# A change to a kernel

A Trainium2 kernel in raw Bass. Each change is traced through the code before it is run; then its result is given, and at the end why.

## The inputs

The reference program's inputs, by name, type and shape:

~~~text
x: float32 [64, 32, 512]
ctx_512: float32 [64, 257, 256]
L0_xattn_Wq: float32 [512, 512]
L0_xattn_Wkv: float32 [1024, 256]
L0_xattn_Wo: float32 [512, 512]
L0_attn_wq: float32 [512, 512]
L0_attn_w_down: float32 [512, 256]
L0_attn_wk_up: float32 [256, 512]
L0_attn_wv_up: float32 [256, 512]
L0_attn_wo: float32 [512, 512]
L0_ffn_Wr: float32 [512, 8]
L0_ffn_W1: float32 [8, 512, 768]
L0_ffn_W2: float32 [8, 768, 512]
L0_ffn_W3: float32 [8, 512, 768]
~~~

## The kernel

This version passes the check below. Parts that the changes do not touch are left out, as marked.

~~~python
from contextlib import ExitStack
import numpy as np
import concourse.bass as bass
from concourse import mybir
from concourse.alu_op_type import AluOpType as ALU
F32 = mybir.dt.float32
F32R = mybir.dt.float32r
I32 = mybir.dt.int32
U32 = mybir.dt.uint32
ACT = mybir.ActivationFunctionType
AX_X = mybir.AxisListType.X
P = 128
# ... lines 13 to 58 left out
def cross_attention(nc, x_in, ctx_in, Wq, Wkv, Wo, x_res, ident, quad_mask, vlast_dram, ahead,
# ... lines 60 to 65 left out
    NQ = C // P
    HD = 32
    BT = P // HD
    CH = 2
# ... lines 70 to 73 left out
    with ExitStack() as ctx:
        def sb(name, shape, dt=F32):
            return ctx.enter_context(nc.sbuf_tensor(name, shape, dt))
        def sem(name):
            return ctx.enter_context(nc.semaphore(name))
# ... lines 79 to 98 left out
        def statistics(dve, i):
# ... lines 100 to 104 left out
            dve.tensor_scalar(mv[:, 1:2], mv[:, 1:2], EPS, None, ALU.add).then_inc(v_ln, 1)
# ... lines 106 to 115 left out
        with ExitStack() as setup:
            def sbs(name, shape, dt=F32):
                return setup.enter_context(nc.sbuf_tensor(name, shape, dt))
# ... lines 119 to 138 left out
            n_split = sum(1 for j in jobs if j[2][1] is not None)
            with nc.Block() as block:
# ... lines 141 to 188 left out
                def _(act):
                    for n, (_load, blocks, (hi, _lo), width) in enumerate(jobs):
                        act.wait_ge(turned, n + 1)
                        act.copy(hi, psum[n % 6][:, 0:len(blocks) * width]).then_inc(hi_done, 1)
                    act.wait_ge(turned, len(jobs) + 1)
                    act.copy(Kl_hi[:].rearrange("p m b -> p (m b)"), psum[6][:, 0:NQ * B]).then_inc(hi_done, 1)
                    act.wait_ge(turned, len(jobs) + 2)
                    act.copy(vl_hi[:], psum[7][0:B, :]).then_inc(hi_done, 1)
# ... lines 197 to 242 left out
        with nc.Block() as block:
# ... lines 244 to 263 left out
            def transpose_z(pe, s, i, j):
                pe.wait_ge(z_got[j], 16 * i + 16)
                for k in range(KL):
                    for c in range(CH):
                        at = (k * CH + c) * P
                        mm = pe.transpose(bank_misc[:, at:at + P], z_in[:, j, c, k * P:(k + 1) * P], ident[:])
# ... lines 270 to 381 left out
            def own_heads(eng, i, j, hhs, done, pe_first):
                for hh in hhs:
                    r = slice(hh * HD, (hh + 1) * HD)
                    src = bank_o[r, :].rearrange("p (m q) -> p m q", m=NQ)[:, :, hh * HD:(hh + 1) * HD]
                    dst = OT[r, :, j * HD:(j + 1) * HD]
                    op = eng.copy(dst, src) if pe_first else eng.tensor_copy(dst, src)
                op.then_inc(done, 1)
            @block.scalar
            def _(act):
                def z_hi(s):
                    act.wait_ge(pe_T, s + 1)
                    act.copy(zT_hi[:].rearrange("p k c q -> p (k c q)"), bank_misc[:]).then_inc(a_T, 1)
                def x_out(i):
                    act.wait_ge(pe_X, i + 1)
                    act.copy(xnT[:].rearrange("p k q -> p (k q)"), bank_misc[:]).then_inc(a_X, 1)
# ... lines 397 to 400 left out
                def spread_hi(i):
                    act.wait_ge(a_Q, i + 1)
                    need(act, pe_S, 4 * BT * i)
                    for hh in range(4):
                        r = slice(hh * HD, (hh + 1) * HD)
                        op = act.copy(Q_hi[r, :, :, r], Qp[r, :].rearrange("p (m b t) -> p m b t", m=NQ, b=BT))
                    op.then_inc(a_Qh, 1)
                def pt_out(s):
                    act.wait_ge(pe_PT, 2 * s + 2)
                    act.copy(PT[:, 1].rearrange("p m q -> p (m q)"), bank_pt[1][:]).then_inc(a_PT, 1)
                    act.wait_ge(pe_PL, s + 1)
                    need(act, g_PL, s)
                    act.copy(pl_parts[:], bank_o[0:LAST_ROWS, 0:P]).then_inc(a_PL, 1)
                def ot_hi(i):
                    act.wait_ge(a_O, BT * i + BT)
                    act.wait_ge(v_O, BT * i + BT)
                    act.copy(OT_hi[:], OT[:]).then_inc(a_OT, 1)
# ... lines 418 to 426 left out
                def body(i, first, last):
                    for j in range(BT):
                        s = BT * i + j
                        some = not (first and j == 0)
                        for h in range(2):
                            act.wait_ge(pe_K, 2 * s + h + 1)
                            act.copy(K_hi[:, 2 * h:2 * h + 2, 0:LAST],
# ... lines 434 to 438 left out
                        for c in range(CH):
                            act.wait_ge(pe_V, 2 * s + c + 1)
                            act.copy(V[:, j % 2, c, :], bank_kv[c][:]).then_inc(a_V, 1)
# ... lines 442 to 464 left out
            def _(dve):
# ... lines 466 to 470 left out
                def spread_lo(i):
                    dve.wait_ge(a_Qh, i + 1)
                    for hh in range(4):
                        r = slice(hh * HD, (hh + 1) * HD)
# ... lines 475 to 477 left out
                def pt_out(s, i, j):
# ... lines 479 to 484 left out
                    low = slice(LO_ROW, LAST_ROWS)
# ... lines 486 to 495 left out
                def add_residual(i):
                    dve.wait_ge(pe_OP, i + 1)
                    dve.tensor_tensor(x_res[:, i, :], bank_misc[:], x_res[:, i, :], ALU.add).then_inc(v_OP, 1)
# ... lines 499 to 501 left out
                def body(i, first, last):
                    for j in range(BT):
# ... lines 504 to 521 left out
                        for m in range(NQ):
# ... lines 523 to 525 left out
                            dve.tensor_reduce(nmax[:, m:m + 1], bank_s[m][:, 0:NK], AX_X, ALU.max,
# ... lines 527 to 575 left out
    def done(self, op, name):
        assert self.names[self.next] == name, (name, self.names[self.next])
        self.next = (self.next + 1) % len(self.names)
        return op.then_inc(self.sem, 1)
    def wait(self, eng, i, name):
        need(eng, self.sem, len(self.names) * i + self.names.index(name) + 1)
def statistics(dve, steps, i, suffix, x, st6, mv, waiter):
    dve.memset(waiter[:], 0.0)
    steps.done(dve.bn_stats(st6[:], x), "stats" + suffix)
    steps.wait(dve, i, "stats" + suffix)
    dve.memset(waiter[:], 0.0)
    steps.done(dve.bn_aggr(mv[:], st6[:]), "aggr" + suffix)
    steps.wait(dve, i, "aggr" + suffix)
    steps.done(dve.tensor_scalar(mv[:, 1:2], mv[:, 1:2], EPS, None, ALU.add), "eps" + suffix)
def normalise(dve, steps, pool_steps, i, suffix, x, mv, rstd, out):
    pool_steps.wait(dve, i, "rstd" + suffix)
    steps.done(dve.tensor_scalar(out[:], x, mv[:, 0:1], rstd[:], ALU.subtract, ALU.mult), "xn" + suffix)
class SelfAttentionWeights:
    def __init__(self, nc, ctx, wq, w_down, wk_up, wv_up, wo, Wr, rope):
        def sb(name, shape):
            return ctx.enter_context(nc.sbuf_tensor(name, shape, F32))
        def rows(name, w):
            return sb(name, [P, w.shape[0] // P, w.shape[1]])
        self.q, self.down, self.k, self.v, self.o = (rows(*a) for a in (
            ("sa_wq", wq), ("sa_down", w_down), ("sa_wk", wk_up), ("sa_wv", wv_up), ("sa_wo", wo)))
        self.router = rows("sa_wr", Wr)
        self.rope = sb("rope_t", [P, 2, rope.shape[1] // 2])
        self.got = ctx.enter_context(nc.semaphore("sa_w_got"))
        self.loads = [(dst, src.rearrange("(k p) c -> p k c", p=P)) for dst, src in (
            (self.q, wq), (self.down, w_down), (self.k, wk_up), (self.v, wv_up), (self.o, wo), (self.router, Wr))]
        self.loads.append((self.rope, rope.rearrange("p (a d) -> p a d", a=2)))
    def load(self, sp):
        for dst, src in self.loads:
            sp.dma_start(dst[:], src).then_inc(self.got, 16)
    def wait(self, eng):
        eng.wait_ge(self.got, 16 * len(self.loads))
def self_attention_and_routing(nc, w, zeroed, ahead, finish, x_res, ident, xs_dram,
                               gate_w, row_all, pick_all, count, region, Tlen):
    n_tile, C = x_res.shape[1], x_res.shape[2]
    E = w.router.shape[2]
    L = w.down.shape[2]
    KC, KL, NQ, HD, BT = C // P, L // P, C // P, 32, P // Tlen
    NH = C // HD
    SCALE = HD ** -0.5
    assert HD == Tlen
    with ExitStack() as ctx:
        def sb(name, shape, dt=F32):
            return ctx.enter_context(nc.sbuf_tensor(name, shape, dt))
        def steps(name, names):
            return Steps(ctx.enter_context(nc.semaphore(name)), names)
        Wdown, Wg, rope_t = w.down, w.router, w.rope
        Wq_hi, Wq_lo = sb("sa_wq_hi", [P, KC, C], F32R), sb("sa_wq_lo", [P, KC, C], F32R)
        Wk_hi, Wk_lo = sb("sa_wk_hi", [P, KL, C], F32R), sb("sa_wk_lo", [P, KL, C], F32R)
        Wv_hi, Wv_lo = sb("sa_wv_hi", [P, KL, C], F32R), sb("sa_wv_lo", [P, KL, C], F32R)
        Wo_hi, Wo_lo = sb("sa_wo_hi", [P, KC, C], F32R), sb("sa_wo_lo", [P, KC, C], F32R)
        split_weights = [(w.k, Wk_hi, Wk_lo), (w.q, Wq_hi, Wq_lo), (w.v, Wv_hi, Wv_lo), (w.o, Wo_hi, Wo_lo)]
        below = sb("below", [P, P])
        ones = sb("ones", [P, P])
        rank8 = sb("rank8", [P, E])
        start8 = sb("start8", [P, E])
        mhalf = sb("sa_mhalf", [P, 1])
        xn, xnT = sb("sa_xn", [P, C]), sb("sa_xnT", [P, KC, P])
        xT_hi, xT_lo = sb("sa_xT_hi", [P, KC, P], F32R), sb("sa_xT_lo", [P, KC, P], F32R)
        latT_hi, latT_lo = sb("latT_hi", [P, KL, P], F32R), sb("latT_lo", [P, KL, P], F32R)
        qraw, kraw = sb("qraw", [P, C]), sb("kraw", [P, C])
        part_cos, part_sin = sb("part_cos", [P, C]), sb("part_sin", [P, C])
        qr, kr = sb("qr", [P, C]), sb("kr", [P, C])
        Vt = sb("Vt", [P, C])
        Qd = sb("Qd", [P, NQ, BT, P])
        KT = sb("sa_KT", [P, NQ, P])
        Ex, Pm = sb("Ex", [P, NQ * BT, Tlen]), sb("Pm", [P, NQ, P])
        mx, sm, ri = sb("mx", [P, NQ * BT]), sb("sm", [P, NQ * BT]), sb("ri", [P, NQ * BT])
        PTd = sb("PTd", [P, NQ, BT, P])
        OT_hi, OT_lo = sb("sa_OT_hi", [P, NQ, P], F32R), sb("sa_OT_lo", [P, NQ, P], F32R)
        xn2, xn2T = sb("xn2", [P, C]), sb("xn2T", [P, KC, P])
        st6, mv, rstd = sb("sa_st6", [P, 6]), sb("sa_mv", [P, 2]), sb("sa_rstd", [P, 1])
        st6b, mvb, rstdb = sb("sb_st6", [P, 6]), sb("sb_mv", [P, 2]), sb("sb_rstd", [P, 1])
        waiter, carrier = sb("sa_waiter", [P, 1]), sb("sa_carrier", [P, 1])
        lg, cand = sb("lg", [P, E]), sb("cand", [P, E])
        oh = sb("oh", [P, 2, E])
        best, top = sb("best", [P, 2]), sb("top", [P, 2])
        both, dest = sb("both", [P, E]), sb("dest", [P, E])
        prod, posf = sb("prod", [P, 2, E]), sb("posf", [P, 2])
        idx = sb("idx", [P, 2], U32)
        dl, ex = sb("dl", [P, 1]), sb("ex", [P, 2])
        bank = [ctx.enter_context(nc.psum_tensor(f"sa_bank{i}", [P, 512], F32)) for i in range(8)]
        c_set = ctx.enter_context(nc.semaphore("sa_c_set"))
        w_hi, w_lo = ctx.enter_context(nc.semaphore("sa_w_hi")), ctx.enter_context(nc.semaphore("sa_w_lo"))
        sent = ctx.enter_context(nc.semaphore("rows_sent"))
        pX, aX, vX = steps("pX", "XT"), steps("aX", "xnT hi"), steps("vX", "lo")
# ... lines 666 to 675 stand in the diff
        def has(i, k):
            return not isinstance(i, int) or i + k < n_tile
        def tiles(eng, body):
            for i in range(2):
                body(i)
            with eng.Fori(2, n_tile - 2) as i:
                body(i)
            for i in range(n_tile - 2, n_tile):
                body(i)
        bank_pv = [bank[b] for b in (6, 7, 4, 5)]
        def flat(t):
            return t[:].rearrange("p k c -> p (k c)")
        with nc.Block() as block:
            @block.sync
            def _(sp):
                ahead(sp)
            @block.tensor
            def _(pe):
                def A_turn(i):
                    vL.wait(pe, i, "xn")
                    aX.wait(pe, i - 1, "xnT")
                    aD.wait(pe, i - 3, "xt2")
                    for k in range(KC):
                        mm = pe.transpose(bank[0][:, k * P:(k + 1) * P], xn[:, k * P:(k + 1) * P], ident[:])
                    pX.done(mm, "XT")
                def A_q(i, half):
                    if half == 0:
                        aX.wait(pe, i, "hi")
                        vX.wait(pe, i, "lo")
                        vC.wait(pe, i - 2, "add")
                    for k in range(half * KC // 2, (half + 1) * KC // 2):
                        mm = product(pe, bank[1][:], (xT_hi[:, k, :], xT_lo[:, k, :]), (Wq_hi[:, k, :], Wq_lo[:, k, :]),
                                     k == 0, k == KC - 1)
                    if half == 1:
                        pA.done(mm, "Q")
                def A_lat(i):
                    aX.wait(pe, i, "xnT")
                    aA.wait(pe, i - 1, "kraw")
                    vD.wait(pe, i - 3, "cnt")
                    for m in range(KL):
                        for k in range(KC):
                            mm = pe.matmul(bank[2][:, m * P:(m + 1) * P], Wdown[:, k, m * P:(m + 1) * P],
                                           xnT[:, k, :], start=(k == 0), stop=(k == KC - 1))
                    pA.done(mm, "lat")
                def A_up(i, b, hi, lo, name):
                    for k in range(KL):
                        mm = product(pe, bank[b][:], (latT_hi[:, k, :], latT_lo[:, k, :]), (hi[:, k, :], lo[:, k, :]),
                                     k == 0, k == KL - 1)
                    pA.done(mm, name)
                def A_k(i):
                    aA.wait(pe, i, "latT")
                    vA.wait(pe, i, "latT")
                    A_up(i, 2, Wk_hi, Wk_lo, "K")
                def A_v(i):
                    aV.wait(pe, i - 1, "V")
                    vD.wait(pe, i - 2, "lg")
                    A_up(i, 3, Wv_hi, Wv_lo, "V")
                def C_turn(i):
                    vD.wait(pe, i, "xn2")
                    if has(i, 2):
                        aX.wait(pe, i + 2, "xnT")
                    for k in range(KC):
                        mm = pe.transpose(bank[0][:, k * P:(k + 1) * P], xn2[:, k * P:(k + 1) * P], ident[:])
                    pD.done(mm, "XT2")
                def C_gate(i):
                    aD.wait(pe, i, "xt2")
                    if has(i, 1):
                        aV.wait(pe, i + 1, "V")
                    for k in range(KC):
                        mm = pe.matmul(bank[3][:, 0:E], xn2T[:, k, :], Wg[:, k, :], start=(k == 0), stop=(k == KC - 1))
                    pD.done(mm, "G")
                def C_rank(i):
                    if has(i, 2):
                        aA.wait(pe, i + 2, "kraw")
                    vD.wait(pe, i, "both")
                    pe.matmul(bank[2][:, 0:E], below[:], both[:], start=True, stop=True)
                    pD.done(pe.matmul(bank[2][:, E:2 * E], ones[:], both[:], start=True, stop=True), "R")
                A_turn(0)
                A_lat(0)
                A_turn(1)
                pe.wait_ge(w_lo, 1)
                A_k(0)
                pe.wait_ge(w_lo, 2)
                A_q(0, 0)
                A_q(0, 1)
                pe.wait_ge(w_lo, 3)
                A_v(0)
                def body(i):
                    behind = not (isinstance(i, int) and i == 0)
                    gA.wait(pe, i, "qr")
                    vC.wait(pe, i - 1, "ov2")
                    for m in range(NQ):
                        mm = pe.transpose(bank[4][:, m * P:(m + 1) * P], qr[:, m * P:(m + 1) * P], ident[:])
                    pB.done(mm, "QT")
                    gA.wait(pe, i, "kr")
                    vC.wait(pe, i - 1, "ov3")
                    for m in range(NQ):
                        mm = pe.transpose(bank[5][:, m * P:(m + 1) * P], kr[:, m * P:(m + 1) * P], ident[:])
# ... lines 774 to 783 stand in the diff
                                           KT[:, m, b * Tlen:(b + 1) * Tlen], start=True, stop=True)
                    pB.done(mm, "S")
                    if behind:
                        C_turn(i - 1)
                    if has(i, 1):
                        A_lat(i + 1)
                    if behind:
                        C_gate(i - 1)
                    if has(i, 2):
                        A_turn(i + 2)
                    if has(i, 1):
                        A_k(i + 1)
                    vB.wait(pe, i, "prob")
                    for m in range(NQ):
                        mm = pe.transpose(bank[5][:, m * P:(m + 1) * P], Pm[:, m, :], ident[:])
                    pC.done(mm, "PT")
# ... lines 800 to 808 stand in the diff
                        pC.done(mm, f"PV{m}")
                    if has(i, 1):
                        A_v(i + 1)
                    if behind:
                        C_rank(i - 1)
                    vC.wait(pe, i, "ov3")
                    if has(i, 1):
                        aA.wait(pe, i + 1, "qraw")
                    if isinstance(i, int) and i == 0:
                        pe.wait_ge(w_lo, 4)
                    for m in range(NQ):
                        mm = product(pe, bank[1][:], (OT_hi[:, m, :], OT_lo[:, m, :]), (Wo_hi[:, m, :], Wo_lo[:, m, :]),
                                     m == 0, m == NQ - 1)
                    pO.done(mm, "OP")
                tiles(pe, body)
                C_turn(n_tile - 1)
                C_gate(n_tile - 1)
                C_rank(n_tile - 1)
            def own(copy, dst, src, parts):
                for q in parts:
# ... lines 829 to 840 stand in the diff
                return bank_pv[m][rows[q], :].rearrange("p (b q) -> p b q", b=BT)[:, :, rows[q]]
            @block.scalar
            def _(act):
                def out(b, n=C):
                    return bank[b][:, 0:n].rearrange("p (k q) -> p k q", q=P)
                def weights_hi(n):
                    raw, hi, _lo = split_weights[n]
                    act.copy(flat(hi), flat(raw)).then_inc(w_hi, 1)
                def A_xnT(i):
                    pX.wait(act, i, "XT")
                    pA.wait(act, i - 1, "lat")
                    vX.wait(act, i - 1, "lo")
                    aX.done(act.copy(xnT[:], out(0)), "xnT")
                def A_hi(i):
                    aX.wait(act, i, "xnT")
                    pA.wait(act, i - 1, "Q")
                    aX.done(act.copy(xT_hi[:], xnT[:]), "hi")
                def A_qraw(i):
                    pA.wait(act, i, "Q")
                    gA.wait(act, i - 1, "q2")
                    aA.done(act.copy(qraw[:], bank[1][:]), "qraw")
                def A_lat(i):
                    pA.wait(act, i, "lat")
                    pA.wait(act, i - 1, "V")
                    aA.done(act.copy(latT_hi[:], out(2, L)), "latT")
                def A_kraw(i):
                    pA.wait(act, i, "K")
                    gA.wait(act, i - 1, "k2")
                    aA.done(act.copy(kraw[:], bank[2][:]), "kraw")
                def A_v(i):
                    pA.wait(act, i, "V")
                    pC.wait(act, i - 1, "PV3")
                    aV.done(act.copy(Vt[:], bank[3][:]), "V")
                def D_turn(i):
                    pD.wait(act, i, "XT2")
                    aD.done(act.copy(xn2T[:], out(0)), "xt2")
                def D_weight(i):
                    vD.wait(act, i, "dl")
                    aD.done(act.activation(ex[:, 0:1], dl[:], ACT.Exp), "ew")
                w.wait(act)
                A_xnT(0)
                weights_hi(0)
                A_lat(0)
                A_hi(0)
                weights_hi(1)
                A_xnT(1)
                A_kraw(0)
                weights_hi(2)
                A_qraw(0)
                A_v(0)
                A_hi(1)
                weights_hi(3)
                act.wait_ge(c_set, 8)
# ... lines 894 to 902 stand in the diff
                    aB.done(act.activation(Ex[:], Ex[:], ACT.Exp, scale=SCALE), "exp")
                    if has(i, 1):
                        A_lat(i + 1)
                    if has(i, 2):
                        A_xnT(i + 2)
# ... lines 908 to 914 stand in the diff
                        pC.wait(act, i, f"PV{m}")
                        if m == 0:
                            pO.wait(act, i - 1, "OP")
                        for half in range(2):
                            aC.done(own(act.copy, lambda q: head_out(OT_hi, m, q), lambda q: head_in(m, q),
                                        (2 * half, 2 * half + 1)), f"ov{m}" if half else f"half{m}")
                        if m == 1 and behind:
                            D_weight(i - 1)
                    if has(i, 2):
                        A_hi(i + 2)
                    if has(i, 1):
                        A_v(i + 1)
                tiles(act, body)
                D_turn(n_tile - 1)
                D_weight(n_tile - 1)
            @block.vector
            def _(dve):
                def weights_lo(n):
                    raw, hi, lo = split_weights[n]
                    dve.wait_ge(w_hi, n + 1)
                    dve.tensor_tensor(flat(lo), flat(raw), flat(hi).bitcast(F32), ALU.subtract).then_inc(w_lo, 1)
                def A_stats(i):
                    statistics(dve, vL, i, "", x_res[:, i, :], st6, mv, waiter)
                def A_norm(i):
                    pX.wait(dve, i - 1, "XT")
                    normalise(dve, vL, gL, i, "", x_res[:, i, :], mv, rstd, xn)
                def A_lat(i):
                    aA.wait(dve, i, "latT")
                    vA.done(dve.tensor_tensor(latT_lo[:], bank[2][:, 0:L].rearrange("p (k q) -> p k q", q=P),
                                              latT_hi[:].bitcast(F32), ALU.subtract), "latT")
                def A_lo(i):
                    aX.wait(dve, i, "hi")
                    vX.done(dve.tensor_tensor(xT_lo[:], xnT[:], xT_hi[:].bitcast(F32), ALU.subtract), "lo")
                def D_stats(i):
                    statistics(dve, vD, i, "2", x_res[:, i, :], st6b, mvb, waiter)
                def D_norm(i):
                    need(dve, sent, 32 * i)
                    normalise(dve, vD, gD, i, "2", x_res[:, i, :], mvb, rstdb, xn2)
                def D_choose(i):
                    pD.wait(dve, i, "G")
                    vD.done(dve.tensor_copy(lg[:], bank[3][:, 0:E]), "lg")
                    for n in range(2):
                        vD.wait(dve, i, "less" if n else "lg")
                        vD.done(dve.tensor_reduce(top[:, n:n + 1], lg[:], AX_X, ALU.max), f"top{n}")
                        vD.wait(dve, i, f"top{n}")
                        vD.done(dve.scalar_tensor_tensor(cand[:], lg[:], top[:, n:n + 1], rank8[:],
                                                         ALU.is_equal, ALU.mult), f"eq{n}")
                        vD.wait(dve, i, f"eq{n}")
                        vD.done(dve.tensor_reduce(best[:, n:n + 1], cand[:], AX_X, ALU.max), f"best{n}")
                        vD.wait(dve, i, f"best{n}")
                        vD.done(dve.tensor_scalar(oh[:, n, :], rank8[:], best[:, n:n + 1], None, ALU.is_equal), f"oh{n}")
                        vD.wait(dve, i, f"oh{n}")
                        if n == 0:
                            vD.done(dve.scalar_tensor_tensor(lg[:], oh[:, 0, :], -3e38, lg[:], ALU.mult, ALU.add), "less")
                    vD.done(dve.tensor_tensor(both[:], oh[:, 0, :], oh[:, 1, :], ALU.add), "both")
                    vD.done(dve.tensor_tensor(dl[:], top[:, 1:2], top[:, 0:1], ALU.subtract), "dl")
                def D_place(i):
                    aD.wait(dve, i, "ew")
                    vD.done(dve.tensor_scalar(ex[:, 1:2], ex[:, 0:1], 1.0, None, ALU.add), "e1")
                    vD.wait(dve, i, "e1")
                    vD.done(dve.reciprocal(gate_w[:, i, 0:1], ex[:, 1:2]), "w0")
                    vD.wait(dve, i, "w0")
                    vD.done(dve.tensor_tensor(gate_w[:, i, 1:2], ex[:, 0:1], gate_w[:, i, 0:1], ALU.mult), "w1")
                    pD.wait(dve, i, "R")
                    vD.done(dve.tensor_tensor(dest[:], bank[2][:, 0:E], count[:], ALU.add), "dest")
                    vD.wait(dve, i, "dest")
                    vD.done(dve.tensor_tensor(prod[:], oh[:], dest[:].unsqueeze(1).to_broadcast([P, 2, E]), ALU.mult), "prod")
                    vD.wait(dve, i, "prod")
                    vD.done(dve.tensor_reduce(posf[:], prod[:], AX_X, ALU.add), "pos")
                    vD.wait(dve, i, "pos")
                    need(dve, sent, 32 * i)
                    dve.tensor_copy(row_all[:, i, :], posf[:])
                    dve.tensor_copy(pick_all[:, i, :], oh[:].rearrange("p n e -> p (n e)"))
                    vD.done(dve.tensor_copy(idx[:], posf[:]), "idx")
                    vD.done(dve.tensor_tensor(count[:], bank[2][:, E:2 * E], count[:], ALU.add), "cnt")
                    vD.wait(dve, i, "cnt")
                A_stats(0)
                A_norm(0)
                w.wait(dve)
                A_stats(1)
                A_norm(1)
                weights_lo(0)
                A_lat(0)
                A_lo(0)
                weights_lo(1)
                weights_lo(2)
                A_lo(1)
                weights_lo(3)
                dve.wait_ge(c_set, 8)
# ... lines 1004 to 1010 stand in the diff
                        A_stats(i + 2)
                    if behind:
                        D_norm(i - 1)
                    pB.wait(dve, i, "S")
                    group = "p (g k) -> p g k"
                    vB.done(dve.tensor_reduce(mx[:], bank[4][:].rearrange(group, k=Tlen), AX_X, ALU.max), "mx")
                    vB.wait(dve, i, "mx")
                    vB.wait(dve, i - 1, "prob")
                    vB.done(dve.tensor_tensor(Ex[:], bank[4][:].rearrange(group, k=Tlen),
                                              mx[:].unsqueeze(2).to_broadcast([P, NQ * BT, Tlen]), ALU.subtract), "sub")
                    if has(i, 2):
                        A_norm(i + 2)
                    aB.wait(dve, i, "exp")
                    vB.done(dve.tensor_reduce(sm[:], Ex[:], AX_X, ALU.add), "sum")
                    if has(i, 1):
                        A_lat(i + 1)
                    vB.wait(dve, i, "sum")
                    vB.done(dve.reciprocal(ri[:], sm[:]), "rec")
                    vB.wait(dve, i, "rec")
# ... lines 1030 to 1036 stand in the diff
                        for q in range(4):
                            if q % 2 == 0:
                                aC.wait(dve, i, f"ov{m}" if q else f"half{m}")
                            op = dve.tensor_tensor(head_out(OT_lo, m, q), head_in(m, q), head_out(OT_hi, m, q).bitcast(F32),
                                                   ALU.subtract)
                        vC.done(op, f"ov{m}")
                    if behind:
                        D_place(i - 1)
                    if has(i, 2):
                        A_lo(i + 2)
                    pO.wait(dve, i, "OP")
                    vC.done(dve.tensor_tensor(x_res[:, i, :], bank[1][:], x_res[:, i, :], ALU.add), "add")
                    vC.wait(dve, i, "add")
                tiles(dve, body)
                D_stats(n_tile - 1)
                D_norm(n_tile - 1)
                D_choose(n_tile - 1)
                D_place(n_tile - 1)
                finish(dve)
            @block.gpsimd
            def _(pool):
                pool.memset(mhalf[:], -0.5).then_inc(c_set, 1)
                pool.memset(ones[:], 1.0).then_inc(c_set, 1)
                pool.wait_ge(c_set, 2)
                def power(steps_in, steps_out, i, suffix, mv_, rstd_):
                    steps_in.wait(pool, i, "eps" + suffix)
                    steps_in.wait(pool, i - 1, "xn" + suffix)
                    steps_out.done(pool.tensor_tensor(rstd_[:], mv_[:, 1:2], mhalf[:], ALU.pow), "rstd" + suffix)
                def rotate(i, name, src, out, out_name, used):
                    aA.wait(pool, i, name + "raw")
                    if name == "k":
                        gA.wait(pool, i - 1, "qr")
                    else:
                        gA.wait(pool, i, "kr")
                    heads = "p (h d) -> p h d"
                    gA.done(pool.tensor_tensor(part_cos[:].rearrange(heads, h=NH), src[:].rearrange(heads, h=NH),
                                               rope_t[:, 0, :].unsqueeze(1).to_broadcast([P, NH, HD]), ALU.mult), name + "1")
                    pair = "p (h f e) -> p h f e"
                    for e in range(2):
                        op = pool.tensor_tensor(
                            part_sin[:].rearrange(pair, h=NH, e=2)[:, :, :, e],
                            src[:].rearrange(pair, h=NH, e=2)[:, :, :, 1 - e],
                            rope_t[:, 1, :].rearrange("p (f e) -> p f e", e=2)[:, :, e].unsqueeze(1)
                            .to_broadcast([P, NH, HD // 2]), ALU.mult)
                    gA.done(op, name + "2")
                    gA.wait(pool, i, name + "2")
                    pB.wait(pool, i - 1, used)
                    gA.done(pool.tensor_tensor(out[:], part_cos[:], part_sin[:], ALU.add), out_name)
                def send(i):
                    vD.wait(pool, i, "idx")
                    pool.tensor_tensor(carrier[:], mhalf[:], mhalf[:], ALU.add)
                    for n in range(2):
                        pool.indirect_dma_start(xs_dram, bass.IndirectOffsetOnAxis(ap=idx[:, n:n + 1], axis=0),
                                                xn2[:], None).then_inc(sent, 16)
                power(vL, gL, 0, "", mv, rstd)
                power(vL, gL, 1, "", mv, rstd)
                pool.memset(Qd[:], 0.0).then_inc(c_set, 1)
                pool.memset(PTd[:], 0.0).then_inc(c_set, 1)
                pool.iota(rank8[:], pattern=[[-1, E]], base=E, channel_multiplier=0,
                          allow_small_or_imprecise_dtypes=True).then_inc(c_set, 1)
                pool.iota(start8[:], pattern=[[region, E]], base=0, channel_multiplier=0,
                          allow_small_or_imprecise_dtypes=True).then_inc(c_set, 1)
                pool.wait_ge(c_set, 6)
                pool.tensor_copy(count[:], start8[:]).then_inc(c_set, 1)
                pool.affine_select(out=below[:], in_=ones[:], compare_op=ALU.is_ge, fill=0.0, base=-1,
                                   pattern=[[1, P]], channel_multiplier=-1).then_inc(c_set, 1)
                w.wait(pool)
                zeroed(pool)
                rotate(0, "k", kraw, kr, "kr", "KT")
                rotate(0, "q", qraw, qr, "qr", "QT")
                pool.wait_ge(c_set, 8)
                def body(i):
# ... lines 1109 to 1112 left out
                    if has(i, 1):
                        rotate(i + 1, "k", kraw, kr, "kr", "KT")
                        rotate(i + 1, "q", qraw, qr, "qr", "QT")
# ... lines 1116 to 1121 left out
class TileTable:
    def __init__(self, nc, ctx, E, n_tile, n_work, rows, region, most, cols):
        def sb(name, shape, dt=F32):
            return ctx.enter_context(nc.sbuf_tensor(name, shape, dt))
        self.E, self.n_work, self.rows, self.region = E, n_work, rows, region
        self.n_step = n_step = most // rows
# ... lines 1128 to 1136 left out
    def constants(self, pool):
# ... lines 1138 to 1140 left out
        pool.iota(self.level[:], pattern=[[self.rows, self.n_step]], base=0, channel_multiplier=0, **imprecise).then_inc(cs, 1)
# ... lines 1142 to 1146 left out
    def scratch(self, nc, ctx, n_pick):
        def sb(name, shape):
            return ctx.enter_context(nc.sbuf_tensor(name, shape, F32))
# ... lines 1150 to 1161 left out
    def fill(self, dve, count):
# ... lines 1163 to 1175 left out
        chain(dve.tensor_reduce(n_t[:], cmp[:], AX_X, ALU.add))
        chain(dve.tensor_scalar(n_t[:, 0:1], n_t[:, 0:1], 1.0, None, ALU.max))
        chain(dve.tensor_tensor(trip[:], each_e(n_t, E), self.upto[:], ALU.mult))
        chain(dve.tensor_reduce(incl[:], trip[:], AX_X, ALU.add))
        chain(dve.tensor_tensor(past[:], each_e(incl, n_work),
                                ks[:].unsqueeze(2).to_broadcast([P, n_work, E]), ALU.is_le))
        chain(dve.tensor_reduce(ek[:], past[:], AX_X, ALU.add))
        chain(dve.tensor_tensor(pastv[:], past[:], each_e(incl, n_work), ALU.mult))
        chain(dve.tensor_reduce(first[:], pastv[:], AX_X, ALU.max))
# ... lines 1185 to 1187 left out
        chain(dve.tensor_scalar(d1[:], d2[:], float(self.rows), None, ALU.mult))
        chain(dve.scalar_tensor_tensor(d3[:], ek[:], float(self.region), d1[:], ALU.mult, ALU.add))
# ... lines 1190 to 1192 left out
    def find_rows(self, dve, row_all, pick_all, gate_w):
# ... lines 1194 to 1198 left out
        chain(dve.tensor_scalar(shift[:], shift[:], float(self.rows), None, ALU.mult))
# ... lines 1200 to 1202 left out
        chain(dve.tensor_reduce(move[:], moved[:], AX_X, ALU.add))
        chain(dve.tensor_tensor(posf[:].rearrange("p i n -> p (i n)"),
                                row_all[:].rearrange("p i n -> p (i n)"), move[:], ALU.add))
# ... lines 1206 to 1209 left out
        for late in range(2):
            for n in range(2):
                chain(dve.tensor_tensor(share[:, :, n], gate_w[:, :, n], less[:, :, n ^ late], ALU.mult))
            chain(dve.tensor_reduce(self.weight[late][:], share[:], AX_X, ALU.add))
class WeightSlot:
# ... lines 1215 to 1219 left out
    def load(self, sp, W1, W3, W2, e):
        cols = slice(self.c * self.pair * P, (self.c + 1) * self.pair * P)
# ... lines 1222 to 1225 left out
def experts(nc, W1, W3, W2, xs_dram, ys_dram, tiles, find_rows, x_res, first_slot, n_work, rows, ident):
# ... lines 1227 to 1232 left out
    CH = rows // P
    W = PAIR * P
    n_rows = xs_dram.shape[0]
    with ExitStack() as ctx:
        def sb(name, shape, dt=F32):
            return ctx.enter_context(nc.sbuf_tensor(name, shape, dt))
        def steps(name, names):
            return Steps(ctx.enter_context(nc.semaphore(name)), names)
# ... lines 1241 to 1244 left out
        xT_hi, xT_lo = sb("xT_hi", [P, KC, rows], F32R), sb("xT_lo", [P, KC, rows], F32R)
        sl, af = sb("sl", [P, 2, rows]), sb("af", [P, 2, rows])
        a_hi, a_lo = sb("a_hi", [P, 2, rows], F32R), sb("a_lo", [P, 2, rows], F32R)
# ... lines 1248 to 1251 left out
        bank = [ctx.enter_context(nc.psum_tensor(f"mo_bank{i}", [P, 512], F32)) for i in range(6)]
        bank_hg, bank_y, bank_x = bank[0:2], bank[2:4], bank[4:6]
# ... lines 1254 to 1261 left out
        pM = steps("pM", "HG0 HG1 Y0 HG2 Y1 HG3 Y2 HG4 Y3 HG5 Y4 Y5")
        pX = steps("pX", "XT")
        pieces = [(c, q) for c in range(NS) for q in range(3)]
        aM, aX = steps("aM", "s0 s1 s2 s3 s4 s5 y"), steps("aX", "x0 x1")
        aW, vW = (steps(n, " ".join(f"p{c}{q}" for c, q in pieces)) for n in ("aW", "vW"))
        vM, vX = steps("vM", " ".join(f"m{j} h{j} a{j}" for j in range(NH)) + " y"), steps("vX", "x0 x1")
# ... lines 1268 to 1274 left out
        with nc.Block() as block:
            @block.sync
            def _(sp):
                def load(k):
                    if isinstance(k, int) and k == 0:
                        e, row = 0, 0
                    else:
                        e = sp.value_load(table[0:1, 0, bass.ds(k, 1)], min_val=0, max_val=E - 1)
                        row = sp.value_load(table[0:1, 1, bass.ds(k, 1)], min_val=0, max_val=n_rows - rows)
                    pX.wait(sp, k - 1, "XT")
                    sp.dma_start(xg[:], xs_dram[bass.ds(row, rows), :].rearrange("(c p) w -> p c w", p=P)).then_inc(x_got, 16)
# ... lines 1286 to 1289 left out
                def store(k):
                    aM.wait(sp, k, "y")
                    vM.wait(sp, k, "y")
                    sp.dma_start(ys_dram[bass.ds(k * rows, rows), :].rearrange("(c p) w -> p c w", p=P), ysb[:]).then_inc(y_put, 16)
# ... lines 1294 to 1301 left out
            def _(pe):
# ... lines 1303 to 1310 left out
                def hg(k, j):
# ... lines 1312 to 1320 left out
                    for a in range(2):
                        for q in range(KC):
                            mm = product(pe, bank_hg[j % 2][:, a * rows:(a + 1) * rows],
# ... lines 1324 to 1350 left out
            def _(act):
                def split(k, c, q):
# ... lines 1353 to 1355 left out
                    aW.done(act.copy(hi, raw), f"p{c}{q}")
                def x_hi(k):
# ... lines 1358 to 1360 left out
                    for c in range(CH):
                        aX.done(act.copy(xT_hi[:, :, c * P:(c + 1) * P],
# ... lines 1363 to 1366 left out
                def body(k, first, last):
                    for j in range(NH):
# ... lines 1369 to 1373 left out
                        aM.done(act.activation(sl[:, j % 2, :], bank_hg[j % 2][:, 0:rows], ACT.Silu), f"s{j}")
# ... lines 1375 to 1381 left out
                    aM.done(act.copy(ysb[:, 0, :], bank_y[0][:]), "y")
# ... lines 1383 to 1387 left out
            def _(dve):
# ... lines 1389 to 1398 left out
                def add_early(i):
                    dve.wait_ge(early_got[i], 16)
                    dve.scalar_tensor_tensor(x_res[:, i, :], early[:, i % RING, :], tiles.weight[0][:, i:i + 1],
                                             x_res[:, i, :], ALU.mult, ALU.add).then_inc(early_in, 1)
# ... lines 1403 to 1405 left out
                def body(k, first, last):
                    for j in range(NH):
                        u = j % 2
                        aM.wait(dve, k, f"s{j}")
                        vM.done(dve.tensor_tensor(af[:, u, :], bank_hg[u][:, rows:2 * rows], sl[:, u, :], ALU.mult), f"m{j}")
# ... lines 1411 to 1437 left out
            def _(pool):
                pool.wait_ge(rows_found, 1)
                pool.wait_ge(y_put, 16 * (n_work - 1))
                for i in range(n_tile):
                    need(pool, early_in, i - RING + 1)
                    need(pool, carried, i)
                    pool.tensor_tensor(carrier[:], one[:], one[:], ALU.add).then_inc(carried, 1)
                    pool.indirect_dma_start(early[:, i % RING, :], None, ys_dram[0:(n_work - 1) * rows, :],
                                            bass.IndirectOffsetOnAxis(ap=tiles.pos[0][:, i:i + 1], axis=0)
                                            ).then_inc(early_got[i], 16)
def combine(nc, x_res, ys_dram, pos, weight, out):
    n_tile, C = x_res.shape[1], x_res.shape[2]
    with ExitStack() as ctx:
# ... lines 1451 to 1455 left out
        with nc.Block() as block:
# ... lines 1457 to 1462 left out
            def _(dve):
                for i in range(n_tile):
                    dve.wait_ge(got[i], 16)
                    dve.scalar_tensor_tensor(x_res[:, i, :], late[:, i, :], weight[:, i:i + 1], x_res[:, i, :],
                                             ALU.mult, ALU.add).then_inc(added, 1)
# ... lines 1468 to 1473 left out
def perceiver_block(nc, x, ctx_512, xWq, xWkv, xWo, wq, w_down, wk_up, wv_up, wo, Wr, W1, W2, W3, rope, out):
# ... lines 1475 to 1478 left out
    rows = 2 * P
    region = n_tok + rows
    n_work = (2 * n_tok - E) // rows + E
    xs = nc.dram_tensor("xs", (E * region + rows, C), F32).ap()
    ys = nc.dram_tensor("ys", (n_work * rows, C), F32).ap()
    v_last = nc.dram_tensor("v_last_rows", (B, 2, C), F32).ap()
    with ExitStack() as ctx:
        def sb(name, shape, dt=F32):
            return ctx.enter_context(nc.sbuf_tensor(name, shape, dt))
# ... lines 1488 to 1498 left out
        tiles = TileTable(nc, ctx, E, n_tile, n_work, rows, region, n_tok, C)
# ... lines 1500 to 1511 left out
        experts(nc, W1, W3, W2, xs, ys, tiles, lambda dve: tiles.find_rows(dve, row_all, pick_all, gate_w), x_res,
                first_slot, n_work, rows, ident)
# ... lines 1514 to 1533 left out
~~~

## The check

Each version is built for the chip and then run in the instruction-level simulator with its race detector on. The run must end, and the outputs must be finite and agree with the reference within bounds. A version can fail by a data race, a semaphore race, a deadlock, NaN or inf, wrong values, a read of memory that it has not written, or a refusal by the build. The simulator fills memory that was never written with NaN and refuses most reads of bytes that still belong to an earlier tile. The race detector takes semaphore waits and drains, with what follows from them, as order. Queue order serves between TensorE's matmuls and transposes, except in the row-tile case below; on another engine it does not order a compute instruction's write after an earlier compute instruction's read, whatever the distance. It also counts as data races, when nothing orders them, two engines on one PSUM bank and 32-partition quadrant, reads included; two matmuls from different row tiles of one tiling mode into one bank and quadrant; and two Pool instructions in which different Q7 cores both read or both write the same 16 partitions, the cores being counted from each operand's start partition. A wait on an engine's compute instruction covers its earlier compute instructions. Most reads of SBUF or PSUM bytes last written under another tensor's name are refused, padding included.

## Change 1, to the kernel above

~~~diff
--- before.py
+++ after.py
@@ -666,10 +666,10 @@
         pA, aA, aV, vA = steps("pA", "lat K Q V"), steps("aA", "latT kraw qraw"), steps("aV", "V"), steps("vA", "latT")
         vL, gL = steps("vL", "stats aggr eps xn"), steps("gL", "rstd")
         gA = steps("gA", "k1 k2 kr q1 q2 qr")
-        pB, aB, vB = steps("pB", "QT KT S"), steps("aB", "q kt exp"), steps("vB", "q mx sub sum rec prob")
+        pB, aB, vB = steps("pB", "QT KT S"), steps("aB", "q0 kt q exp"), steps("vB", "q0 q mx sub sum rec prob")
         pC, pO, pD = steps("pC", "PT PV0 PV1 PV2 PV3"), steps("pO", "OP"), steps("pD", "XT2 G R")
-        aC, aD = steps("aC", "pt " + " ".join(f"half{m} ov{m}" for m in range(NQ))), steps("aD", "xt2 ew")
-        vC = steps("vC", "pt ov0 ov1 ov2 ov3 add")
+        aC, aD = steps("aC", "pt0 pt " + " ".join(f"half{m} ov{m}" for m in range(NQ))), steps("aD", "xt2 ew")
+        vC = steps("vC", "pt0 pt ov0 ov1 ov2 ov3 add")
         vD = steps("vD", "stats2 aggr2 eps2 xn2 lg top0 eq0 best0 oh0 less top1 eq1 best1 oh1 both dl e1 w0 w1 "
                          "dest prod pos idx cnt")
         gD = steps("gD", "rstd2")
@@ -774,10 +774,11 @@
                     pB.done(mm, "KT")
                     if has(i, 1):
                         A_q(i + 1, 0)
-                    aB.wait(pe, i, "q")
-                    vB.wait(pe, i, "q")
                     aB.wait(pe, i, "kt")
                     for m in range(NQ):
+                        if m % 2 == 0:
+                            aB.wait(pe, i, "q" if m else "q0")
+                            vB.wait(pe, i, "q" if m else "q0")
                         for b in range(BT):
                             at = (m * BT + b) * Tlen
                             mm = pe.matmul(bank[4][:, at:at + Tlen], Qd[:, m, b, :],
@@ -800,9 +801,10 @@
                     if has(i, 1):
                         A_q(i + 1, 1)
                     aV.wait(pe, i, "V")
-                    aC.wait(pe, i, "pt")
-                    vC.wait(pe, i, "pt")
                     for m in range(NQ):
+                        if m % 2 == 0:
+                            aC.wait(pe, i, "pt" if m else "pt0")
+                            vC.wait(pe, i, "pt" if m else "pt0")
                         vC.wait(pe, i - 1, f"ov{m}")
                         mm = pe.matmul(bank_pv[m][:], Vt[:, m * P:(m + 1) * P],
                                        PTd[:, m].rearrange("p b q -> p (b q)"), start=True, stop=True)
@@ -829,12 +831,13 @@
                     op = copy(dst(q), src(q))
                 return op
             rows = [slice(q * HD, (q + 1) * HD) for q in range(4)]
-            def split_q(copy, parts):
-                return own(copy, lambda q: Qd[rows[q], :, :, rows[q]],
-                           lambda q: bank[4][rows[q], :].rearrange("p (m b t) -> p m b t", m=NQ, b=BT), parts)
-            def split_p(copy, parts):
-                return own(copy, lambda q: PTd[rows[q], :, q, :],
-                           lambda q: bank[5][rows[q], :].rearrange("p (m q) -> p m q", m=NQ), parts)
+            halves = (slice(0, NQ // 2), slice(NQ // 2, NQ))
+            def split_q(copy, parts, ms):
+                return own(copy, lambda q: Qd[rows[q], ms, :, rows[q]],
+                           lambda q: bank[4][rows[q], :].rearrange("p (m b t) -> p m b t", m=NQ, b=BT)[:, ms], parts)
+            def split_p(copy, parts, ms):
+                return own(copy, lambda q: PTd[rows[q], ms, q, :],
+                           lambda q: bank[5][rows[q], :].rearrange("p (m q) -> p m q", m=NQ)[:, ms], parts)
             def head_out(t, m, q):
                 return t[rows[q], m, :].rearrange("p (b t) -> p b t", b=BT)
             def head_in(m, q):
@@ -894,9 +897,10 @@
                 def body(i):
                     behind = not (isinstance(i, int) and i == 0)
                     pB.wait(act, i, "QT")
-                    aB.done(split_q(act.copy, (0, 1, 2)), "q")
+                    aB.done(split_q(act.copy, (0, 1, 2), halves[0]), "q0")
                     pB.wait(act, i, "KT")
                     aB.done(act.copy(KT[:], out(5)), "kt")
+                    aB.done(split_q(act.copy, (0, 1, 2), halves[1]), "q")
                     if behind:
                         D_turn(i - 1)
                     vB.wait(act, i, "sub")
@@ -908,7 +912,8 @@
                     if has(i, 1):
                         A_kraw(i + 1)
                     pC.wait(act, i, "PT")
-                    aC.done(split_p(act.copy, (0, 1)), "pt")
+                    aC.done(split_p(act.copy, (0, 1), halves[0]), "pt0")
+                    aC.done(split_p(act.copy, (0, 1), halves[1]), "pt")
                     if has(i, 1):
                         A_qraw(i + 1)
                     for m in range(NQ):
@@ -1004,7 +1009,8 @@
                 def body(i):
                     behind = not (isinstance(i, int) and i == 0)
                     pB.wait(dve, i, "QT")
-                    vB.done(split_q(dve.tensor_copy, (3,)), "q")
+                    vB.done(split_q(dve.tensor_copy, (3,), halves[0]), "q0")
+                    vB.done(split_q(dve.tensor_copy, (3,), halves[1]), "q")
                     if behind:
                         D_stats(i - 1)
                     if has(i, 2):
@@ -1030,7 +1036,8 @@
                     vB.done(dve.tensor_tensor(Pm[:].rearrange("p m (b k) -> p (m b) k", k=Tlen), Ex[:],
                                               ri[:].unsqueeze(2).to_broadcast([P, NQ * BT, Tlen]), ALU.mult), "prob")
                     pC.wait(dve, i, "PT")
-                    vC.done(split_p(dve.tensor_copy, (2, 3)), "pt")
+                    vC.done(split_p(dve.tensor_copy, (2, 3), halves[0]), "pt0")
+                    vC.done(split_p(dve.tensor_copy, (2, 3), halves[1]), "pt")
                     if behind:
                         D_choose(i - 1)
                     for m in range(NQ):
~~~

### Trace

1. The hunks, in order.
- Lines 666-675: `aB` becomes "q0 kt q exp" (4 steps a tile), `vB` gains "q0" (7), `aC` gains "pt0" (10), `vC` gains "pt0" (7).
- Lines 774-783: TensorE's waits on "q" move into the `m` loop: "q0" before m=0, "q" before m=2. These guard the score matmuls, which read `Qd` and `KT` and write `bank[4]`.
- Lines 800-808: the same for "pt0"/"pt" before the PV matmuls, which read `PTd` and write `bank_pv[m]` = banks 6, 7, 4, 5.
- Lines 829-840: `split_q` and `split_p` take a slice `ms` of the `m` axis; `halves` = (0:2, 2:4).
- Lines 894-902: ScalarE copies the first half of `bank[4]` ("q0"), then `KT` ("kt"), then the second half ("q").
- Lines 908-914: ScalarE copies `bank[5]` to `PTd` in two halves.
- Lines 1004-1010 and 1030-1036: VectorE does the same for parts (3,) and (2, 3).

2. Constants. The steps run to "PV3" and "ov3", so NQ = 4 and C = 512. `rows` uses four slices of HD = 32, and `assert HD == Tlen` gives BT = 4. A bank is [128, 512] fp32, 2 KiB a partition.

3. Step names. `done` asserts that names come in the declared order. ScalarE issues q0, kt, q, exp on `aB`, and pt0, pt, half0, ov0, ... on `aC`. VectorE issues q0, q, mx, sub, sum, rec, prob on `vB`, and pt0, pt, ov0..ov3, add on `vC`. All four agree with the new lists. `wait` computes `len(self.names) * i + self.names.index(name) + 1`, so the untouched waits follow the new lengths. On `aB`: tile 0 has q0=1, kt=2, q=3, exp=4; tile 2 has 9, 10, 11, 12; tile i has 4i+1..4i+4. On `vB`: q0=7i+1, q=7i+2. The body of `need` is among the lines left out.

4. New operands. `split_q`: the destination `Qd[rows[q], ms, :, rows[q]]` is [32, 2, 4, 32]; the source, `bank[4]` viewed as (m b t) and cut by `[:, ms]`, is [32, 2, 4, 32]. Half 0 is columns 0-255, half 1 columns 256-511. `split_p`: `PTd[rows[q], ms, q, :]` is [32, 2, 128], and the source is [32, 2, 128]. Partitions come from dim 0, the writes go to SBUF in fp32, and ScalarE and VectorE may both read PSUM. The two halves together write what the single copy wrote; the off-diagonal bytes of `Qd` and `PTd` come from `pool.memset(Qd[:], 0.0)` and `pool.memset(PTd[:], 0.0)`. No tensor is added.

5. Can the new order deadlock? TensorE issues "QT", "KT", `A_q(i + 1, 0)`, then waits for `aB` "kt". ScalarE's q0 and q need only `pB.wait(act, i, "QT")`, kt needs "KT", and no wait stands between kt and q. VectorE's q0 and q need only "QT". None of them waits on "S", so every new wait can be met.

6. Do ScalarE and VectorE collide while copying? ScalarE reads `rows[0..2]` of `bank[4]` (partitions 0-95) and VectorE `rows[3]` (96-127). For `bank[5]`, ScalarE has quadrants 0, 1 and VectorE 2, 3. The quadrants stay disjoint in both halves.

7. Are the reads of `Qd` by the score matmuls covered? m=0, 1 read `Qd[:, 0:2]`, written by the q0 copies, behind `aB.wait(pe, i, "q0")` and `vB.wait(pe, i, "q0")`. m=2, 3 read `Qd[:, 2:4]` behind the "q" waits. The read-after-write on SBUF holds for each half.

8. Are the writes of the score matmuls into `bank[4]` ordered against the copies out of `bank[4]`? The output is `bank[4][:, at:at + Tlen]` with `at = (m * BT + b) * Tlen`. For m=0 `at` is 0, 32, 64, 96; for m=1 it is 128 to 224. The stationary operand `Qd[:, m, b, :]` has 128 columns, so each matmul writes all 128 partitions, all four quadrants. Before the change all sixteen matmuls stood behind "q" on both engines, which meant that `bank[4]` had been read out completely. Those two waits are removed from that place.

9. Tile 0 by hand. Before m=0 TensorE holds `aB` >= 2 (kt; the q0 wait for 1 adds nothing) and `vB` >= 1. ScalarE's next instructions after kt are the three copies of `split_q(act.copy, (0, 1, 2), halves[1])`, reading `bank[4]` columns 256-511 on quadrants 0-2; they raise `aB` to 3. VectorE's next instruction after q0 reads columns 256-511 on quadrant 3 and raises `vB` to 2. TensorE waits for 3 and 2 only before m=2. So the eight matmuls of m=0, 1 write columns 0-255 with no semaphore between them and those four reads.

10. Does an earlier TensorE wait cover those reads indirectly? Between "QT" and the m loop TensorE waits on `gA` "kr" of tile i, `vC` "ov3" of tile i-1, in `A_q(1, 0)` on `aX` "hi" of tile 1, `vX` "lo" of tile 1 and `vC` "add" of tile -1, and on `aB` "kt" of tile i. `A_hi(1)` and `A_lo(1)` are issued in the prologues, ahead of `body(0)`, so they cover nothing in it. In the other direction, ScalarE and VectorE wait on `pB` "S" only later (`pB.wait(dve, i, "S")` follows the copies). The accesses are unordered both ways. The same holds for a middle tile (i=2: `aB` 10 held, 11 needed; `vB` 15 held, 16 needed) and for the last, where `A_q` is skipped.

11. Do disjoint columns save it? The bytes differ (0-255 against 256-511). The Trainium skill, "PSUM — Partial Sum Buffer", states that a TensorE write and a ScalarE or VectorE read on one bank and quadrant collide even at different addresses, and that guards go by bank and quadrant. The check counts two engines on one bank and quadrant as a data race. Here TensorE meets ScalarE on quadrants 0-2 and VectorE on quadrant 3 of `bank[4]`: an unordered bank conflict in tile 0.

12. The PV half. m=0, 1 write banks 6 and 7 while the "pt" copies read `bank[5]`: different banks. They read `PTd[:, 0]` and `PTd[:, 1]`, covered by "pt0"; the "pt" copies write `PTd[:, 2:4]`, other bytes. m=2 writes bank 4 and m=3 writes bank 5, both after `aC.wait(pe, i, "pt")` and `vC.wait(pe, i, "pt")` at m=2, which cover the last reads of `bank[5]`. That split is sound.

13. Reuse across tiles. The `Qd` copies of tile i wait for "QT" of tile i, a TensorE instruction later than the scores of tile i-1; the `PTd` copies wait for "PT" likewise. The PT transposes into `bank[5]` follow the "kt" wait.

14. Weighing. Names, shapes and counts agree, no cycle appears, and the PV split is closed by the waits at m=2. The one fault is the score matmuls for m=0, 1 writing `bank[4]` unordered against the second-half copies from the same bank and quadrants. The order is missing on every schedule and is met in tile 0, before any output exists. The forecast is a data race by PSUM bank conflict.

Verdict before the run: it fails with a data race (chance of passing: 4 in 100).

### Result

The version failed with a data race.

~~~text
PsumBankConflict: PSUM bank conflict (core 0): PE WRITE(sa_bank4) and the earlier Activation READ(sa_bank4) both use PSUM bank 4, partitions 0-31, and nothing orders them: the earlier instruction is Activation instruction #976 and engine PE is only synchronized with Activation instructions through #975.
Prior Instruction I-3806 : ACT TensorCopy out=[dt.float32@Qd_set+1024:[[2048, 32], [128, 8], [1, 32]]] in=[dt.float32@sa_bank4_set+256:[[512, 32], [1, 256]]] 
Current Instruction I-3121 :  PE Matmult wait:S[vB]>=1 out=[dt.float32@sa_bank4_set:[[512, 128], [1, 32]]] in=[dt.float32@sa_KT_set:[[512, 128], [1, 32]], dt.float32@Qd_set:[[2048, 128], [1, 128]]] start_tensor_calc=True stop_tensor_calc=True tile_size=(128, 128) tile_position=(0, 0) 
~~~

## Trying a fix

Steps 8 to 11 found this: I-3121, a score matmul waiting only vB>=1, meets I-3806, ScalarE's second-half copy #976, on bank 4. Scores need a bank apart from the copies' source; with `QT` in bank 6, the early start survives, unlike with a full "q" wait.

~~~diff
--- before.py
+++ after.py
@@ -766,5 +766,5 @@
                     vC.wait(pe, i - 1, "ov2")
                     for m in range(NQ):
-                        mm = pe.transpose(bank[4][:, m * P:(m + 1) * P], qr[:, m * P:(m + 1) * P], ident[:])
+                        mm = pe.transpose(bank[6][:, m * P:(m + 1) * P], qr[:, m * P:(m + 1) * P], ident[:])
                     pB.done(mm, "QT")
                     gA.wait(pe, i, "kr")
@@ -835,5 +835,5 @@
             def split_q(copy, parts, ms):
                 return own(copy, lambda q: Qd[rows[q], ms, :, rows[q]],
-                           lambda q: bank[4][rows[q], :].rearrange("p (m b t) -> p m b t", m=NQ, b=BT)[:, ms], parts)
+                           lambda q: bank[6][rows[q], :].rearrange("p (m b t) -> p m b t", m=NQ, b=BT)[:, ms], parts)
             def split_p(copy, parts, ms):
                 return own(copy, lambda q: PTd[rows[q], ms, q, :],
~~~

The copies read bank 6 while scores write bank 4. The new risk is bank 6's other user, PV0: its readers of tile i-1 precede "ov2", awaited before `QT`, and PV0 of tile i follows the "q" waits. Bank 4's PV2 readers are covered by "ov3" before the scores, and its softmax readers by "prob" before PV2. No tensor or semaphore is added, so a pass is likely. Chance of passing: 93 in 100.

The patched version passed the check.

The pass confirms that scores in `bank[4]` and copies from `bank[6]` clear the check; the patched version was not run on a chip. It cures the fault, adds no wait and keeps the change's early start. The unchanged `vC.wait(pe, i - 1, "ov2")` is later than `bank[6]` needs: "ov0" covers it, though no run tested that. "waiting only vB>=1" is the printed instruction's own wait; TensorE already holds `aB` >= 2.

## Why change 1 failed

The rule, in the message and in the Trainium skill, "PSUM — Partial Sum Buffer": two engines on one bank and quadrant need an order, even at disjoint columns. Before the change the "q" waits on both engines stood ahead of all sixteen score matmuls.

A chip would be harmed when the accesses overlap (not run): that page reports status 1004 and mostly wrong data for colliding reads.

The trace in hindsight. Steps 8 to 11 decided it: step 9 set what TensorE holds against the `halves[1]` copies, and step 11 applied the bank and quadrant rule; steps 8, 9 and 11 hold. Step 10 is right that the accesses are unordered, but ScalarE's printed body has no wait on `pB` "S": it comes after "S" only through other waits, such as `vB` "sub", which also follow the copies.

The message confirms the ScalarE pair on partitions 0-31 and, for the operands it prints, the shapes of steps 2 and 4; its wait fits tile 0. The VectorE pair on quadrant 3 is not reported; the patched version removes it by the same move, since both engines copy through `split_q`. That version keeps the "pt0"/"pt" waits, which agrees with step 12 in the simulator. The semaphore values of steps 3, 9 and 10 rested on `need`, whose body is left out.

To carry over. When a PSUM evacuation is split in halves so that TensorE can start after the first, check which bank the early matmuls write: if it is the bank and quadrant that the second half still reads, disjoint columns do not protect it.
